# Reordering of the two attention layers' pipeline across ACT, DVE, Pool and PE, with the query copies moved to ACT and the numerator sum moved to other tiles

A Trainium2 kernel in raw Bass, reviewed for correctness before it was run.

## The reference

~~~python
import numpy as np
import jax
import jax.numpy as jnp
def _softmax(x, axis=-1):
    return jax.nn.softmax(x, axis=axis)
def _gelu(x):
    return jax.nn.gelu(x, approximate=True)
def _silu(x):
    return jax.nn.silu(x)
def _sigmoid(x):
    return jax.nn.sigmoid(x)
def _layernorm(x, axis=-1, eps=1e-05):
    m = jnp.mean(x, axis=axis, keepdims=True)
    v = jnp.var(x, axis=axis, keepdims=True)
    return (x - m) / jnp.sqrt(v + eps)
def _scatter_add(tgt, idx, src, axis=0):
    return tgt.at[idx].add(src)
def _segment_sum(src, seg, n):
    return jax.ops.segment_sum(src, seg, n)
kernel_name = 'mk_adj_preln_d4_adj_r2_94daf9'
def setup_inputs(seed: int=0):
    np.random.seed(seed)
    _w = jnp.asarray
    def _rec_inputs():
        import jax
        import jax.numpy as jnp
        _gk = jax.random.key(seed)
        x = -0.0003929 + 0.9999 * jax.random.normal(jax.random.fold_in(_gk, 1), (32, 256, 512), jnp.float32)
        _w = (1.0 + jnp.arange(256, dtype=jnp.float32)) ** (-0.5)
        _w = _w / _w.mean()
        _pij = jnp.clip(0.015625 * _w[:, None] * _w[None, :], 0.0, 1.0)
        _a = jax.random.uniform(jax.random.fold_in(_gk, 2), (256, 256)) < _pij
        _a = jnp.logical_or(_a, jnp.swapaxes(_a, -1, -2))
        _a = jnp.logical_or(_a, jnp.eye(256, dtype=bool))
        _af = _a.astype(jnp.float32)
        _af = _af * jax.random.uniform(jax.random.fold_in(_gk, 3), (256, 256), jnp.float32, 0.05, 0.198159)
        adj = _af
        return (x, adj)
    x, adj = _rec_inputs()
    def _L0_gnn_setup():
        import jax, jax.numpy as jnp
        import numpy as np
        NEG_SLOPE = 0.01
        key = jax.random.key(seed)
        k1, k2, k3, k4, k5 = jax.random.split(key, 5)
        B, C, N, O = (32, 256, 512, 256)
        x = jax.random.normal(k1, (B, C, N), dtype=jnp.float32)
        wq = jax.random.normal(k2, (C,), dtype=jnp.float32) * (1.0 / np.sqrt(C))
        wk = jax.random.normal(k3, (C,), dtype=jnp.float32) * (1.0 / np.sqrt(C))
        wm = jax.random.normal(k4, (O, C), dtype=jnp.float32) * (1.0 / np.sqrt(C))
        bm = jax.random.normal(k5, (O,), dtype=jnp.float32) * 0.01
        return {'x': x, 'wq': wq, 'wk': wk, 'wm': wm, 'bm': bm}
    _L0_gnn_all = _L0_gnn_setup()
    _L0_gnn_in = {k: v for k, v in _L0_gnn_all.items() if k in ('wq', 'wk', 'bm')}
    del _L0_gnn_all
    def _L1_gnn_setup():
        import jax, jax.numpy as jnp
        import numpy as np
        EPS = 1e-08
        def _row_stochastic_causal(A, causal_mask):
            A = A * causal_mask
            deg = jnp.maximum(A.sum(axis=-1, keepdims=True), EPS)
            return A / deg
        key = jax.random.key(seed)
        k = jax.random.split(key, 5)
        B, N, D = (4, 1024, 512)
        s = 1.0 / np.sqrt(D)
        h = jax.random.normal(k[0], (B, N, D), dtype=jnp.float32)
        W_lang = jax.random.normal(k[1], (D, D), dtype=jnp.float32) * s
        W_grav = jax.random.normal(k[2], (D, D), dtype=jnp.float32) * s
        W_V = jax.random.normal(k[3], (D, D), dtype=jnp.float32) * s
        W_O = jax.random.normal(k[4], (D, D), dtype=jnp.float32) * s
        causal_mask = jnp.tril(jnp.ones((N, N), dtype=jnp.float32))
        gate_logit = jnp.zeros((), jnp.float32)
        log_sigma = jnp.zeros((), jnp.float32)
        return {'h': h, 'causal_mask': causal_mask, 'W_lang': W_lang, 'W_grav': W_grav, 'W_V': W_V, 'W_O': W_O, 'gate_logit': gate_logit, 'log_sigma': log_sigma}
    _L1_gnn_all = _L1_gnn_setup()
    _L1_gnn_in = {k: v for k, v in _L1_gnn_all.items() if k in ('W_lang', 'W_grav', 'W_V', 'W_O', 'gate_logit', 'log_sigma')}
    del _L1_gnn_all
    def _L2_gnn_setup():
        import jax, jax.numpy as jnp
        import numpy as np
        DIM = 199
        K_HOP = 3
        def _khop_support(n, k):
            A = np.eye(n, dtype=np.float64)
            idx = np.arange(n)
            A[idx, (idx + 1) % n] = 1.0
            A[(idx + 1) % n, idx] = 1.0
            S = np.linalg.matrix_power(A, k)
            return (S > 0).astype(np.float32)
        key = jax.random.key(seed)
        kx, kk = jax.random.split(key)
        batch, n, f = (128, DIM, 512)
        x = jax.random.normal(kx, (batch, n, f), dtype=jnp.float32)
        support = jnp.asarray(_khop_support(n, K_HOP))
        limit = float(np.sqrt(6.0 / (n + n)))
        kernel = jax.random.uniform(kk, (n, n), minval=-limit, maxval=limit, dtype=jnp.float32)
        bias = jnp.zeros((f,), dtype=jnp.float32)
        return {'x': x, 'support': support, 'kernel': kernel, 'bias': bias}
    _L2_gnn_all = _L2_gnn_setup()
    _L2_gnn_in = {k: v for k, v in _L2_gnn_all.items() if k in ('bias',)}
    del _L2_gnn_all
    def _L3_gnn_setup():
        import jax, jax.numpy as jnp
        import numpy as np
        NEG_SLOPE = 0.01
        key = jax.random.key(seed)
        k1, k2, k3, k4, k5 = jax.random.split(key, 5)
        B, C, N, O = (32, 256, 512, 256)
        x = jax.random.normal(k1, (B, C, N), dtype=jnp.float32)
        wq = jax.random.normal(k2, (C,), dtype=jnp.float32) * (1.0 / np.sqrt(C))
        wk = jax.random.normal(k3, (C,), dtype=jnp.float32) * (1.0 / np.sqrt(C))
        wm = jax.random.normal(k4, (O, C), dtype=jnp.float32) * (1.0 / np.sqrt(C))
        bm = jax.random.normal(k5, (O,), dtype=jnp.float32) * 0.01
        return {'x': x, 'wq': wq, 'wk': wk, 'wm': wm, 'bm': bm}
    _L3_gnn_all = _L3_gnn_setup()
    _L3_gnn_in = {k: v for k, v in _L3_gnn_all.items() if k in ('wq', 'wk', 'bm')}
    del _L3_gnn_all
    return {'x': x, 'adj': adj, 'L0_gnn_wq': _L0_gnn_in['wq'], 'L0_gnn_wk': _L0_gnn_in['wk'], 'L0_gnn_bm': _L0_gnn_in['bm'], 'L1_gnn_W_lang': _L1_gnn_in['W_lang'], 'L1_gnn_W_grav': _L1_gnn_in['W_grav'], 'L1_gnn_W_V': _L1_gnn_in['W_V'], 'L1_gnn_W_O': _L1_gnn_in['W_O'], 'L1_gnn_gate_logit': _L1_gnn_in['gate_logit'], 'L1_gnn_log_sigma': _L1_gnn_in['log_sigma'], 'L2_gnn_bias': _L2_gnn_in['bias'], 'L3_gnn_wq': _L3_gnn_in['wq'], 'L3_gnn_wk': _L3_gnn_in['wk'], 'L3_gnn_bm': _L3_gnn_in['bm']}
def reference(x, adj, L0_gnn_wq, L0_gnn_wk, L0_gnn_bm, L1_gnn_W_lang, L1_gnn_W_grav, L1_gnn_W_V, L1_gnn_W_O, L1_gnn_gate_logit, L1_gnn_log_sigma, L2_gnn_bias, L3_gnn_wq, L3_gnn_wk, L3_gnn_bm):
    import jax
    import jax.numpy as jnp
    def _L0_gnn_ref(x, wq, wk, wm, bm):
        import jax, jax.numpy as jnp
        import numpy as np
        NEG_SLOPE = 0.01
        q = jnp.einsum('c,bcn->bn', wq, x)
        k = jnp.einsum('c,bcn->bn', wk, x)
        scores = q[:, None, :] + k[:, :, None]
        scores = jnp.where(scores > 0, scores, NEG_SLOPE * scores)
        att = jax.nn.softmax(scores, axis=-1)
        agg = jnp.einsum('bcn,bmn->bcm', x, att)
        out = jnp.einsum('oc,bcm->bom', wm, agg) + bm[None, :, None]
        return jax.nn.relu(out)
    def _L1_gnn_ref(h, causal_mask, W_lang, W_grav, W_V, W_O, gate_logit, log_sigma):
        import jax, jax.numpy as jnp
        import numpy as np
        EPS = 1e-08
        def _row_stochastic_causal(A, causal_mask):
            A = A * causal_mask
            deg = jnp.maximum(A.sum(axis=-1, keepdims=True), EPS)
            return A / deg
        z_l = jnp.einsum('bnd,ed->bne', h, W_lang)
        z_g = jnp.einsum('bnd,ed->bne', h, W_grav)
        v = jnp.einsum('bnd,ed->bne', h, W_V)
        N = h.shape[-2]
        not_eye = 1.0 - jnp.eye(N, dtype=h.dtype)
        zn = z_l / jnp.maximum(jnp.linalg.norm(z_l, axis=-1, keepdims=True), EPS)
        A_l = jnp.maximum(jnp.einsum('bnd,bmd->bnm', zn, zn), 0.0) * not_eye
        sq = jnp.sum(z_g * z_g, axis=-1, keepdims=True)
        d2 = jnp.maximum(sq + jnp.swapaxes(sq, -1, -2) - 2.0 * jnp.einsum('bnd,bmd->bnm', z_g, z_g), 0.0)
        sigma = jnp.exp(log_sigma)
        A_g = jnp.exp(-d2 / (2.0 * sigma * sigma)) * not_eye
        K_l = _row_stochastic_causal(A_l, causal_mask)
        K_g = _row_stochastic_causal(A_g, causal_mask)
        w_l = jax.nn.sigmoid(gate_logit)
        K = w_l * K_l + (1.0 - w_l) * K_g
        out = jnp.einsum('bnm,bmd->bnd', K, v)
        return jnp.einsum('bnd,ed->bne', out, W_O)
    def _L2_gnn_ref(x, support, kernel, bias):
        import jax, jax.numpy as jnp
        import numpy as np
        DIM = 199
        K_HOP = 3
        def _khop_support(n, k):
            A = np.eye(n, dtype=np.float64)
            idx = np.arange(n)
            A[idx, (idx + 1) % n] = 1.0
            A[(idx + 1) % n, idx] = 1.0
            S = np.linalg.matrix_power(A, k)
            return (S > 0).astype(np.float32)
        W = support * kernel
        out = jnp.einsum('bnf,nm->bmf', x, W)
        out = out + bias
        return out
    def _L3_gnn_ref(x, wq, wk, wm, bm):
        import jax, jax.numpy as jnp
        import numpy as np
        NEG_SLOPE = 0.01
        q = jnp.einsum('c,bcn->bn', wq, x)
        k = jnp.einsum('c,bcn->bn', wk, x)
        scores = q[:, None, :] + k[:, :, None]
        scores = jnp.where(scores > 0, scores, NEG_SLOPE * scores)
        att = jax.nn.softmax(scores, axis=-1)
        agg = jnp.einsum('bcn,bmn->bcm', x, att)
        out = jnp.einsum('oc,bcm->bom', wm, agg) + bm[None, :, None]
        return jax.nn.relu(out)
    h = jnp.maximum(_layernorm(x, axis=-1), 0.0)
    x = x + _L0_gnn_ref(h, L0_gnn_wq, L0_gnn_wk, adj, L0_gnn_bm)
    h = jnp.maximum(_layernorm(x, axis=-1), 0.0)
    x = x + _L1_gnn_ref(h, adj, L1_gnn_W_lang, L1_gnn_W_grav, L1_gnn_W_V, L1_gnn_W_O, L1_gnn_gate_logit, L1_gnn_log_sigma)
    h = jnp.maximum(_layernorm(x, axis=-1), 0.0)
    x = x + _L2_gnn_ref(h, adj, adj, L2_gnn_bias)
    h = jnp.maximum(_layernorm(x, axis=-1), 0.0)
    x = x + _L3_gnn_ref(h, L3_gnn_wq, L3_gnn_wk, adj, L3_gnn_bm)
    return x
_drawn_inputs = setup_inputs
def setup_inputs(seed=0):
    import zlib
    import numpy as np
    out = dict(_drawn_inputs(seed))
    spreads = {'L2_gnn_bias': (0.0, 0.1)}
    factors = {'L0_gnn_wq': 8.0,
     'L0_gnn_wk': 8.0,
     'L0_gnn_bm': 8.0,
     'L1_gnn_W_lang': 7.162,
     'L3_gnn_wq': 8.0,
     'L3_gnn_wk': 8.0,
     'L3_gnn_bm': 8.0}
    for name, (base, spread) in spreads.items():
        noise = np.random.default_rng([zlib.crc32(name.encode()), seed]).standard_normal(out[name].shape)
        drawn = base * np.exp(spread * noise) if base else spread * noise
        out[name] = jnp.asarray(drawn.astype(out[name].dtype))
    for name, factor in factors.items():
        out[name] = (out[name] * factor).astype(out[name].dtype)
    return out
~~~

## The kernel before

This version passed the check below.

Parts that the change does not touch are left out, as marked.

~~~python
from contextlib import ExitStack
import concourse.bass as bass
from concourse import mybir
F32 = mybir.dt.float32
F32R = mybir.dt.float32r
ALU = mybir.AluOpType
ACT = mybir.ActivationFunctionType
AX = mybir.AxisListType
P = 128
LN_EPS = 1e-5
NORM_EPS = 1e-8
SLOPE = 0.01
FIRST_LOOPED = 4
SMALL_LOADS = 10
def emit(nc, x, adj, wq0, wk0, bm0, w_lang, w_grav, w_v, w_o, gate, log_sigma, bias2, wq3, wk3, bm3, out):
    B, C, N = x.shape
    CT = C // P
    NT = N // P
    D = N
    DT = D // P
    YC = C + 2
    assert B % 2 == 0 and B > FIRST_LOOPED and NT == 4 and CT == 2
# ... lines 23 to 25 left out
    with ctx:
        def sb(name, shape, dt=F32):
            return ctx.enter_context(nc.sbuf_tensor(name, shape, dt))
        def ps(name, shape):
            return ctx.enter_context(nc.psum_tensor(name, shape, F32))
# ... lines 31 to 60 left out
        y = [split(f"y{a}", [P, NT, C]) for a in range(2)]
        q_col = sb("q_col", [P, 2, NT])
        q_max1 = sb("q_max1", [P, 2])
        q_max = sb("q_max", [P, 2])
# ... lines 65 to 69 left out
        v_row = sb("v_row", [P, N])
        e_full = sb("e_full", [P, NT, N])
        e_sum = sb("e_sum", [P, N])
        e_hl = [split(f"e{a}", [P, NT, N]) for a in range(2)]
        rec = sb("rec", [P, N])
        o_buf = sb("o_buf", [P, 2, CT, N])
        h_t = split("h_t", [P, DT, C])
        z_l = split("z_l", [P, DT, C])
# ... lines 78 to 92 left out
        weight = sb("weight", [P, 2 * CT])
        room = [x_a[:, :, :, :].rearrange("p a t n -> p (a t) n"), o_buf[:, :, :, :].rearrange("p a t n -> p (a t) n")]
        adj_in = norm[:, 0, :].rearrange("p (t c) -> p t c", t=CT)
        w_o_t = e_full
        w2_full = mix_l
        ps_a = ps("ps_a", [P, 2, 512])
# ... lines 99 to 101 left out
        ps_7 = ps("ps_7", [P, 512])
        ps_y = [ps_a, ps_c]
        ps_keys = [ps_7, ps_6]
        ps_sums = ps_6
# ... lines 106 to 115 left out
        def one(name):
            return ctx.enter_context(nc.semaphore(name))
# ... lines 118 to 167 left out
        zg_lo = one("zg_lo")
        x1_done = one("x1_done")
        x2_done = one("x2_done")
        x_bias = one("x_bias")
# ... lines 172 to 174 left out
        pool_go = one("pool_go")
        y_done = by_attention("y_done")
        keys_done = by_attention("keys_done")
        sums_done = by_attention("sums_done")
        o_done = by_attention("o_done")
        q_read = by_attention("q_read")
        q_maxed = by_attention("q_maxed")
        q_all = by_attention("q_all")
        q_subbed = by_attention("q_subbed")
        exp_q_done = by_attention("exp_q_done")
        y_hi_01 = by_attention("y_hi_01")
# ... lines 186 to 195 left out
        e_lo_01 = by_attention("e_lo_01")
        e_lo_23 = by_attention("e_lo_23")
        e_pairs = by_attention("e_pairs")
        e_summed = by_attention("e_summed")
        log_sum = by_attention("log_sum")
        rec_done = by_attention("rec_done")
        o_scaled = by_attention("o_scaled")
        o_relu = by_attention("o_relu")
        stats_done = by_layer("stats_done")
        mean_var_done = by_layer("mean_var_done")
# ... lines 206 to 222 left out
        def later(e):
            return not isinstance(e, int) or e > 0
        def other_e_used(eng, a, e, step):
            if a == 1 and exists(e + 2):
                eng.wait_ge(step[0], e + 3)
# ... lines 228 to 235 left out
        def _(sp):
# ... lines 237 to 248 left out
            def body(b, k, turn):
                next_k, next_turn = (1, turn) if k == 0 else (0, turn + 1)
                if exists(b + 1):
                    if later(b):
                        sp.wait_ge(x2_done, b)
                    else:
                        sp.wait_ge(setup_pe, 7)
                    sp.dma_start(x_a[:, next_k, :, :], x_view[b + 1]).then_inc(loaded[next_k], 16)
                if exists(b - 2):
                    sp.wait_ge(x4_done, b - 1)
                    sp.dma_start(out_view[b - 2], o_buf[:, 1, :, :]).then_inc(stored, 16)
            steps(sp, body)
            sp.wait_ge(stored, 16 * B)
        @block.tensor
        def _(pe):
            def passes(out, left, right, start, stop):
                nc.tensor.matmul(out, left[0], right[0], start=start, stop=False, skip_group_check=True)
                nc.tensor.matmul(out, left[0], right[1], start=False, stop=False, skip_group_check=True)
                return nc.tensor.matmul(out, left[1], right[0], start=False, stop=stop, skip_group_check=True)
            def transposed(bank_pair, w, half):
                for q in range(2):
                    for t in range(DT):
                        c = (2 * half + q) * P
                        last = nc.tensor.transpose(bank_pair[:, q, t * P:(t + 1) * P], w[:, t, c:c + P], ident[:, :])
                return last
            def setup():
# ... lines 275 to 295 left out
                pe.wait_ge(setup_lo, 5)
                for half, pair in ((0, ps_a), (1, ps_b)):
                    for q in range(2):
                        c = (2 * half + q) * P
                        for t in range(DT):
                            last = nc.tensor.matmul(pair[:, q, :], room[1][:, t, c:c + P], w_o_t[:, t, :],
                                                    start=(t == 0), stop=(t == DT - 1))
                    last.then_inc(setup_pe, 1)
            def project(a, e):
                h = (h_a, h_b)[a]
                pe.wait_ge(h_lo[(0, 3)[a]], e + 1)
                if a == 0 and later(e):
                    pe.wait_ge(zl_lo, e)
                if a == 1 and exists(e + 2):
                    pe.wait_ge(y_lo[0], e + 3)
                elif a == 1 and exists(e + 1):
                    pe.wait_ge(zg_lo, e + 2)
                elif a == 1:
                    pe.wait_ge(o_scaled[1], e)
                for n in range(NT):
                    if a == 0 and n == 2 and later(e):
                        pe.wait_ge(zg_lo, e)
                    for t in range(CT):
                        last = passes(ps_y[n // 2][:, n % 2, 0:YC],
                                      [x[:, t, n * P:(n + 1) * P] for x in h], [w[:, t, :] for w in wy],
                                      t == 0, t == CT - 1)
                last.then_inc(y_done[a], 1)
                if a == 0 and later(e - 1):
                    pe.wait_ge(kt_lo, e - 1)
                if a == 1 and later(e):
                    pe.wait_ge(log_sum[1], e)
                for t in range(CT):
                    last = passes(ps_keys[a][:, :], [w[:, t, :] for w in wk_rep[a]], [x[:, t, :] for x in h],
                                  t == 0, t == CT - 1)
                last.then_inc(keys_done[a], 1)
            def attend(a, e):
                pe.wait_ge(y_lo[a], e + 1)
                if a == 0 and later(e - 1):
                    pe.wait_ge(y_lo[1], e - 1)
                for o, half in (((0, 0), (1, 0), (0, 1), (1, 1)) if a == 0 else ((0, 0), (0, 1), (1, 0), (1, 1))):
                    pe.wait_ge((e_lo_01, e_lo_23)[half][a], e + 1)
                    if a == 1 and half == 0 and exists(e + 1):
                        pe.wait_ge(pv_lo[o], e + 2)
                    for n in (2 * half, 2 * half + 1):
                        last = passes(ps_o[a][:, o, :], [v[:, n, o * P:(o + 1) * P] for v in y[a]],
                                      [v[:, n, :] for v in e_hl[a]], n == 0, n == NT - 1)
                    if o == 0 and half == 1:
                        pe.wait_ge(e_summed[a], e + 1)
                        if a == 0 and later(e - 1):
                            pe.wait_ge(row_clamped[1], e - 1)
                        elif a == 0 and later(e):
                            pe.wait_ge(log_sum[0], e)
                        if a == 1 and exists(e + 2):
                            pe.wait_ge(log_sum[0], e + 3)
                        nc.tensor.matmul(ps_sums[:, :], ones[:, :], e_sum[:, :], start=True,
                                         stop=True).then_inc(sums_done[a], 1)
                last.then_inc(o_done[a], 1)
            def grams(e):
                pe.wait_ge(zg_lo, e + 1)
                if later(e):
                    pe.wait_ge(x3_done, e)
                for gram, z in ((gram_l, z_l), (gram_g, z_g)):
                    for n in range(CT):
                        for t in range(DT):
                            last = passes(gram[:, n, :], [v[:, t, n * P:(n + 1) * P] for v in z],
                                          [v[:, t, :] for v in z], n == 0 and t == 0, t == DT - 1)
                last.then_inc(gram_done, 1)
            def add_lengths(e):
# ... lines 364 to 443 left out
                    pe.wait_ge(ht_lo, b + 1)
                    if later(b - 1):
                        pe.wait_ge(o_scaled[1], b - 1)
                    elif later(b):
                        pe.wait_ge(pv_lo[1], b)
                    z_of(ps_zl, lang_t, zl_done)
                    z_of(ps_zg, grav_t, zg_done)
                if exists(b - 1):
                    fixed(b - 1)
            setup()
            steps(pe, body)
        @block.scalar
        def _(act):
            def setup():
                nc.scalar.preload_act_table_set("natural_log_exp_and_others")
                act.wait_ge(setup_load[0], SMALL_LOADS * 16)
                nc.scalar.activation(scal[:, 2:3], scal[:, 1:2], ACT.Exp, scale=-2.0)
                nc.scalar.activation(scal[:, 3:4], scal[:, 0:1], ACT.Exp, scale=-1.0)
                nc.scalar.copy(wqk[0][:, :, :, :], wqk_col[:, :, :, :]).then_inc(setup_scal, 1)
                act.wait_ge(setup_pe, 1)
                nc.scalar.copy(wy[0][:, :, 0:C], ps_6[:, :].rearrange("p (t c) -> p t c", t=CT)).then_inc(setup_hi, 1)
                for n in range(8):
                    act.wait_ge(setup_pe, n + 2)
                    rows = slice(2 * (n % 2), 2 * (n % 2) + 2)
                    target = (lang_t[0], grav_t[0], w_o_t, vo_t[0])[n // 2]
                    source = (ps_a, ps_b, ps_c, ps_a, ps_b, ps_c, ps_a, ps_b)[n]
                    nc.scalar.copy(target[:, rows, :], source[:, :, :]).then_inc(setup_hi, 1)
            def y_high(a, e):
                act.wait_ge(q_read[a], e + 1)
                if later(e):
                    act.wait_ge(o_done[a], e)
                nc.scalar.copy(y[a][0][:, 0:2, :], ps_y[0][:, :, 0:C]).then_inc(y_hi_01[a], 1)
                nc.scalar.copy(y[a][0][:, 2:4, :], ps_y[1][:, :, 0:C]).then_inc(y_hi_23[a], 1)
            def exponentials(a, e):
                act.wait_ge(q_subbed[a], e + 1)
                if later(e):
                    act.wait_ge(e_23[a], e)
                nc.scalar.activation(exp_q[:, a, :], q_sub[:, a, :], ACT.Exp).then_inc(exp_q_done[a], 1)
                act.wait_ge(keys_done[a], e + 1)
                other_e_used(act, a, e, e_23)
                nc.scalar.activation(u_row[:, :], ps_keys[a][:, :], ACT.Relu, bias=q_min[:, a:a + 1], scale=-1.0)
                nc.scalar.activation(v_row[:, :], ps_keys[a][:, :], ACT.Relu,
                                     bias=q_max[:, a:a + 1]).then_inc(row_clamped[a], 1)
                act.wait_ge(row_clamped[a], e + 1)
                nc.scalar.activation(u_row[:, :], u_row[:, :], ACT.Exp, scale=SLOPE - 1.0).then_inc(row_exped[a], 1)
                other_e_used(act, a, e, e_summed)
                other_e_used(act, a, e, e_lo_23)
                for n in range(NT):
                    nc.scalar.activation(e_full[:, n, :], v_row[:, :], ACT.Exp, bias=q_slope[:, a, n:n + 1],
                                         scale=SLOPE - 1.0).then_inc(e_v[a], 1)
            def value_high(n, e):
                act.wait_ge(pv_done[n], e + 1)
                nc.scalar.copy(pv[0][:, n, :], ps_a[:, n, :]).then_inc(pv_hi[n], 1)
            def e_high_01(a, e):
                act.wait_ge(e_01[a], e + 1)
                nc.scalar.copy(e_hl[a][0][:, 0:2, :], e_full[:, 0:2, :]).then_inc(e_hi_01[a], 1)
            def e_high_23(a, e):
                act.wait_ge(e_23[a], e + 1)
                nc.scalar.copy(e_hl[a][0][:, 2:4, :], e_full[:, 2:4, :]).then_inc(e_hi_23[a], 1)
            def inverse_sums(a, e):
                act.wait_ge(sums_done[a], e + 1)
                if a == 0 and later(e - 2):
                    act.wait_ge(o_scaled[1], e - 2)
                elif a == 0 and later(e):
                    act.wait_ge(o_scaled[0], e)
                if a == 1 and exists(e + 2):
                    act.wait_ge(o_scaled[0], e + 3)
                elif a == 1 and later(e):
                    act.wait_ge(o_scaled[1], e)
                nc.scalar.activation(rec[:, :], ps_sums[:, :], ACT.Ln).then_inc(log_sum[a], 1)
                act.wait_ge(log_sum[a], e + 1)
                nc.scalar.activation(rec[:, :], rec[:, :], ACT.Exp, scale=-1.0).then_inc(rec_done[a], 1)
            def biased_relu(a, e):
                act.wait_ge(o_scaled[a], e + 1)
                for o in range(CT):
                    last = nc.scalar.activation(o_buf[:, a, o, :], o_buf[:, a, o, :], ACT.Relu,
                                                bias=bm_col[:, a, o:o + 1])
                last.then_inc(o_relu[a], 1)
            def h_high(layer, e):
                act.wait_ge(norm_done[layer], e + 1)
                if layer == 0 and later(e):
                    act.wait_ge(keys_done[0], e)
                if layer == 2 and later(e):
                    act.wait_ge(keys_done[1], e)
                if layer == 3:
                    act.wait_ge(l2_done, e + 1)
                h = h_a if layer == 0 else h_b
                nc.scalar.activation(h[0][:, :, :], norm[:, :, :], ACT.Relu).then_inc(h_hi[layer], 1)
            def body(b, k, turn):
                if exists(b):
                    y_high(0, b)
                if exists(b - 2):
                    h_high(3, b - 2)
                if exists(b):
                    exponentials(0, b)
                    e_high_01(0, b)
                if exists(b - 2):
                    y_high(1, b - 2)
                if exists(b):
                    e_high_23(0, b)
                if exists(b - 1):
                    act.wait_ge(grav_arg, b)
                    nc.scalar.activation(mix_g[:, :, :], mix_g[:, :, :], ACT.Exp, scale=inv_var).then_inc(grav_exp, 1)
                if exists(b - 1):
                    value_high(0, b - 1)
                if exists(b - 2):
                    exponentials(1, b - 2)
                    e_high_01(1, b - 2)
                    e_high_23(1, b - 2)
                if exists(b):
                    inverse_sums(0, b)
                if exists(b - 1):
                    value_high(1, b - 1)
                if exists(b - 1):
                    act.wait_ge(kt_done, b)
                    nc.scalar.copy(k_t[0], ps_kt).then_inc(kt_hi, 1)
                if exists(b):
                    biased_relu(0, b)
                if exists(b - 2):
                    inverse_sums(1, b - 2)
                if exists(b):
                    act.wait_ge(ht_done, b + 1)
                    if later(b):
                        act.wait_ge(pv_done[1], b)
                    nc.scalar.activation(h_t[0][:, :, :], ps_ht, ACT.Relu).then_inc(ht_hi, 1)
                if exists(b - 2):
                    biased_relu(1, b - 2)
                if exists(b - 1):
                    h_high(2, b - 1)
                if exists(b):
                    act.wait_ge(zl_done, b + 1)
                    if later(b):
                        act.wait_ge(kp_done, b)
                    nc.scalar.copy(z_l[0][:, :, :], ps_zl).then_inc(zl_hi, 1)
                if exists(b + 1):
                    h_high(0, b + 1)
                if exists(b):
                    act.wait_ge(zg_done, b + 1)
                    nc.scalar.copy(z_g[0][:, :, :], ps_zg).then_inc(zg_hi, 1)
            setup()
            steps(act, body)
        @block.vector
        def _(dve):
            def low(out_lo, full, hi):
                return nc.vector.tensor_tensor(out_lo, full, hi.bitcast(F32), ALU.subtract)
            def setup():
# ... lines 590 to 592 left out
                dve.wait_ge(setup_ident, 2)
                nc.vector.tensor_scalar(off_diag[:, :], ident[:, :], -1.0, 1.0, ALU.mult, ALU.add)
                dve.wait_ge(setup_scal, 1)
                low(wqk[1][:, :, :, :], wqk_col[:, :, :, :], wqk[0][:, :, :, :])
# ... lines 597 to 599 left out
                for a in range(2):
                    for half in range(2):
                        part = wqk[half][:, a, :, :].bitcast(F32)
                        for t in range(CT):
                            nc.vector.tensor_copy(wk_rep[a][half][:, t, :], part[:, 1, t:t + 1].to_broadcast([P, P]))
                            nc.vector.tensor_copy(wy[half][:, t, C + a:C + a + 1], part[:, 0, t:t + 1])
                nc.vector.tensor_tensor(w2_full[:, :, :], adj_in, adj_in, ALU.mult)
                for t in range(CT):
                    for c in range(CT):
                        block_of = lambda m: m[:, t, c * P:(c + 1) * P]
                        if t == c:
                            last = nc.vector.tensor_tensor(block_of(adj_off), block_of(adj_in), off_diag[:, :], ALU.mult)
                        else:
                            last = nc.vector.tensor_copy(block_of(adj_off), block_of(adj_in))
                last.then_inc(setup_dve, 1)
                dve.wait_ge(setup_dve, 2)
                nc.vector.tensor_scalar(weight[:, CT:2 * CT], w_l.to_broadcast([P, CT]), -1.0, 1.0, ALU.mult, ALU.add)
                nc.vector.tensor_copy(w2[0][:, :, :], w2_full[:, :, :]).then_inc(setup_dve, 1)
                dve.wait_ge(setup_dve, 3)
# ... lines 619 to 640 left out
                if layer == 3 and exists(e + 2):
                    dve.wait_ge(h_lo[0], e + 3)
                elif layer == 3:
                    dve.wait_ge(h_lo[2], e + 1)
                if layer == 1 and later(e - 1):
                    dve.wait_ge(h_lo[3], e - 1)
                elif layer == 1:
                    dve.wait_ge(h_lo[0], e + 1)
                if layer == 2 and exists(e + 1):
                    dve.wait_ge(ht_done, e + 2)
                elif layer == 2:
                    dve.wait_ge(h_lo[3], e)
                if layer == 0 and later(e - 1):
                    dve.wait_ge(h_lo[2], e - 1)
                elif layer == 0 and later(e):
                    dve.wait_ge(h_lo[0], e)
                for t in range(CT):
                    last = nc.vector.tensor_scalar(norm[:, t, :], x_in[:, t, :], mean_var[:, layer, t, 0:1],
                                                   rstd[:, layer, t:t + 1], ALU.subtract, ALU.mult)
                last.then_inc(norm_done[layer], 1)
            def h_low(layer, e):
                dve.wait_ge(h_hi[layer], e + 1)
                h = h_a if layer == 0 else h_b
                nc.vector.scalar_tensor_tensor(h[1][:, :, :].rearrange("p t n -> p (t n)"),
                                               norm[:, :, :].rearrange("p t n -> p (t n)"), 0.0,
                                               h[0][:, :, :].bitcast(F32).rearrange("p t n -> p (t n)"),
                                               ALU.max, ALU.subtract).then_inc(h_lo[layer], 1)
            def queries(a, e):
                dve.wait_ge(y_done[a], e + 1)
                if later(e):
                    dve.wait_ge(q_subbed[a], e)
                for g in range(2):
                    last = nc.vector.tensor_copy(q_col[:, a, 2 * g:2 * g + 2], ps_y[g][:, :, C + a])
                last.then_inc(q_read[a], 1)
                dve.wait_ge(q_read[a], e + 1)
                if later(e):
                    dve.wait_ge(q_all[a], e)
                nc.vector.reduce_max(q_max1[:, a:a + 1], q_col[:, a, :], axis=AX.X).then_inc(q_maxed[a], 1)
            def y_low(a, e):
                dve.wait_ge(y_hi_01[a], e + 1)
                low(y[a][1][:, 0:2, :], ps_y[0][:, :, 0:C], y[a][0][:, 0:2, :]).then_inc(y_lo_01[a], 1)
                dve.wait_ge(y_hi_23[a], e + 1)
                low(y[a][1][:, 2:4, :], ps_y[1][:, :, 0:C], y[a][0][:, 2:4, :]).then_inc(y_lo[a], 1)
            def shift_queries(a, e):
                dve.wait_ge(q_all[a], e + 1)
                if later(e):
                    dve.wait_ge(exp_q_done[a], e)
                    dve.wait_ge(row_clamped[a], e)
                    dve.wait_ge(e_v[a], NT * e)
                nc.vector.tensor_scalar(q_min[:, a:a + 1], q_max[:, a:a + 1], -1.0, None, ALU.mult)
                nc.vector.tensor_scalar(q_sub[:, a, :], q_col[:, a, :], q_max[:, a:a + 1], None, ALU.subtract)
                nc.vector.tensor_scalar(q_slope[:, a, :], q_col[:, a, :], q_max[:, a:a + 1], SLOPE, ALU.subtract,
                                        ALU.mult).then_inc(q_subbed[a], 1)
            def numerators(half, a, e):
                dve.wait_ge(exp_q_done[a], e + 1)
                dve.wait_ge(row_exped[a], e + 1)
                for n in (2 * half, 2 * half + 1):
                    dve.wait_ge(e_v[a], NT * e + n + 1)
                    last = nc.vector.scalar_tensor_tensor(e_full[:, n, :], u_row[:, :], exp_q[:, a, n:n + 1],
                                                          e_full[:, n, :], ALU.mult, ALU.max)
                last.then_inc((e_01, e_23)[half][a], 1)
            def e_low(a, e):
                dve.wait_ge(e_hi_23[a], e + 1)
                low(e_hl[a][1][:, 2:4, :], e_full[:, 2:4, :], e_hl[a][0][:, 2:4, :]).then_inc(e_lo_23[a], 1)
            def value_low(n, e):
                dve.wait_ge(pv_hi[n], e + 1)
                low(pv[1][:, n, :], ps_a[:, n, :], pv[0][:, n, :]).then_inc(pv_lo[n], 1)
# ... lines 708 to 731 left out
            def gravity(e):
# ... lines 733 to 735 left out
                for n in range(CT):
                    last = nc.vector.tensor_scalar(mix_g[:, n, :], gram_g[:, n, :], half_sq[:, n:n + 1], 0.0,
                                                   ALU.add, ALU.min)
                last.then_inc(grav_arg, 1)
            def mixing_kernels(e):
# ... lines 741 to 757 left out
                last.then_inc(mixed_g, 1)
            def mixing_sum(e):
                dve.wait_ge(mixed_g, e + 1)
                nc.vector.tensor_tensor(degree[:, 0:CT], degree[:, 0:CT], inv_norm[:, :], ALU.mult).then_inc(degrees, 1)
# ... lines 762 to 772 left out
                for n in range(CT):
                    last = nc.vector.scalar_tensor_tensor(mix_l[:, n, :], mix_l[:, n, :], coef[:, n:n + 1],
                                                          mix_g[:, n, :], ALU.mult, ALU.add)
                last.then_inc(k_done, 1)
            def scale_out(a, e):
                dve.wait_ge(rec_done[a], e + 1)
                dve.wait_ge(o_done[a], e + 1)
                if a == 0 and later(e):
                    dve.wait_ge(x1_done, e)
                if a == 1 and later(e):
                    dve.wait_ge(stored, 16 * e)
                nc.vector.tensor_tensor(o_buf[:, a, :, :], ps_o[a][:, :, :],
                                        rec[:, :].unsqueeze(1).to_broadcast([P, CT, N]), ALU.mult).then_inc(o_scaled[a], 1)
            def body(b, k, turn):
                x_now, x_other = x_a[:, k, :, :], x_a[:, 1 - k, :, :]
                x_b_old, x_b_last = x_b[:, k, :, :], x_b[:, 1 - k, :, :]
                if exists(b - 2):
                    dve.wait_ge(l2_done, b - 1)
                    dve.wait_ge(x_bias, b - 1)
                    nc.vector.tensor_tensor(x_b_old, x_b_old, ps_b[:, :, :], ALU.add).then_inc(x3_done, 1)
                    dve.wait_ge(x3_done, b - 1)
                    norm_stats(3, b - 2, x_b_old)
                if exists(b):
                    queries(0, b)
                if exists(b - 2):
                    normalise(3, b - 2, x_b_old)
                if exists(b):
                    y_low(0, b)
                if exists(b - 2):
                    h_low(3, b - 2)
                if exists(b):
                    shift_queries(0, b)
                if exists(b - 1):
                    gram_diagonals(b - 1)
                if exists(b):
                    numerators(0, 0, b)
                if exists(b - 1):
                    inverse_norms(b - 1)
                if exists(b - 2):
                    queries(1, b - 2)
                if exists(b):
                    numerators(1, 0, b)
                if exists(b - 2):
                    y_low(1, b - 2)
                    shift_queries(1, b - 2)
                if exists(b):
                    e_low(0, b)
                if exists(b - 1):
                    gravity(b - 1)
                if exists(b - 1):
                    mixing_kernels(b - 1)
                if exists(b - 2):
                    numerators(0, 1, b - 2)
                    numerators(1, 1, b - 2)
                if exists(b - 1):
                    value_low(0, b - 1)
                    mixing_sum(b - 1)
                if exists(b - 2):
                    e_low(1, b - 2)
                if exists(b):
                    scale_out(0, b)
                if exists(b - 1):
                    value_low(1, b - 1)
                    dve.wait_ge(kt_hi, b)
                    low(k_t[1], ps_kt, k_t[0]).then_inc(kt_lo, 1)
                if exists(b):
                    dve.wait_ge(o_relu[0], b + 1)
                    nc.vector.tensor_tensor(x_now, x_now, o_buf[:, 0, :, :], ALU.add).then_inc(x1_done, 1)
                    dve.wait_ge(x1_done, b + 1)
                    norm_stats(1, b, x_now)
                    normalise(1, b, x_now)
                if exists(b - 2):
                    scale_out(1, b - 2)
                if exists(b):
                    dve.wait_ge(ht_hi, b + 1)
                    nc.vector.scalar_tensor_tensor(h_t[1][:, :, :].rearrange("p t c -> p (t c)"),
                                                   ps_c[:, :, :].rearrange("p q c -> p (q c)"), 0.0,
                                                   h_t[0][:, :, :].bitcast(F32).rearrange("p t c -> p (t c)"),
                                                   ALU.max, ALU.subtract).then_inc(ht_lo, 1)
                if exists(b - 1):
                    dve.wait_ge(kp_done, b)
                    if later(b - 2):
                        dve.wait_ge(x4_done, b - 2)
                    nc.vector.tensor_tensor(x_b_last, x_other, ps_b[:, :, :], ALU.add).then_inc(x2_done, 1)
                    dve.wait_ge(x2_done, b)
                    norm_stats(2, b - 1, x_b_last)
                    normalise(2, b - 1, x_b_last)
                if exists(b + 1):
                    next_k, next_turn = (1, turn) if k == 0 else (0, turn + 1)
                    dve.wait_ge(loaded[next_k], 16 * next_turn + 16)
                    norm_stats(0, b + 1, x_other)
                if exists(b - 1):
                    h_low(2, b - 1)
                if exists(b + 1):
                    normalise(0, b + 1, x_other)
                if exists(b):
# ... lines 869 to 872 left out
                if exists(b):
                    dve.wait_ge(zg_hi, b + 1)
                    low(z_g[1][:, :, :], ps_zg, z_g[0][:, :, :]).then_inc(zg_lo, 1)
            setup()
            steps(dve, body)
        @block.gpsimd
        def _(pool):
            def setup():
                nc.gpsimd.memset(ident[:, :], 0.0).then_inc(setup_ident, 1)
                pool.wait_ge(setup_ident, 1)
                nc.gpsimd.affine_select(out=ident[:, :], in_=ident[:, :], compare_op=ALU.not_equal, fill=1.0,
                                        base=0, pattern=[[-1, P]], channel_multiplier=1).then_inc(setup_ident, 1)
                pool.wait_ge(setup_const, 1)
                pool.wait_ge(setup_load[0], SMALL_LOADS * 16)
            def largest_query(a, e):
                pool.wait_ge(q_maxed[a], e + 1)
                if later(e):
                    pool.wait_ge(row_clamped[a], e)
                    pool.wait_ge(q_subbed[a], e)
                pool.sem_inc(pool_go, 1)
                nc.gpsimd.partition_all_reduce(q_max[:, a:a + 1], q_max1[:, a:a + 1], P, bass.bass_isa.ReduceOp.max).then_inc(q_all[a], 1)
            def e_low(a, e):
                pool.wait_ge(e_hi_01[a], e + 1)
                nc.gpsimd.tensor_tensor(e_hl[a][1][:, 0:2, :], e_full[:, 0:2, :], e_hl[a][0][:, 0:2, :].bitcast(F32),
                                        ALU.subtract).then_inc(e_lo_01[a], 1)
            def sum_numerators(a, e):
                pool.wait_ge(e_23[a], e + 1)
                pool.wait_ge(e_lo_01[a], e + 1)
                nc.gpsimd.tensor_tensor(e_full[:, 0:2, :], e_full[:, 0:2, :], e_full[:, 2:4, :],
                                        ALU.add).then_inc(e_pairs[a], 1)
                pool.wait_ge(e_pairs[a], e + 1)
                other_e_used(pool, a, e, sums_done)
                nc.gpsimd.tensor_tensor(e_sum[:, :], e_full[:, 0, :], e_full[:, 1, :], ALU.add).then_inc(e_summed[a], 1)
            def deviation(layer, e):
                pool.wait_ge(mean_var_done[layer], e + 1)
                if later(e):
                    pool.wait_ge(rstd_done[layer], e)
                nc.gpsimd.tensor_tensor(var_eps[:, layer, :], mean_var[:, layer, :, 1], eps_col[:, :],
                                        ALU.add).then_inc(var_eps_done[layer], 1)
                pool.wait_ge(var_eps_done[layer], e + 1)
                if later(e):
                    pool.wait_ge(norm_done[layer], e)
                nc.gpsimd.tensor_tensor(rstd[:, layer, :], var_eps[:, layer, :], mhalf_col[:, :],
                                        ALU.pow).then_inc(rstd_done[layer], 1)
            def body(b, k, turn):
                if exists(b - 2):
                    deviation(3, b - 2)
                if exists(b):
                    largest_query(0, b)
                if exists(b - 1):
                    pool.wait_ge(norm_clamped, b)
                    if later(b - 1):
                        pool.wait_ge(degrees, b - 1)
                    nc.gpsimd.tensor_tensor(inv_norm[:, :], norm2[:, :], mhalf_col[:, :], ALU.pow).then_inc(norm_inv, 1)
                if exists(b - 2):
                    largest_query(1, b - 2)
                if exists(b):
                    e_low(0, b)
                    sum_numerators(0, b)
                if exists(b - 2):
                    e_low(1, b - 2)
# ... lines 934 to 936 left out
                if exists(b - 2):
                    pool.wait_ge(o_relu[1], b - 1)
                    nc.gpsimd.tensor_tensor(o_buf[:, 1, :, :], o_buf[:, 1, :, :], x_b[:, k, :, :], ALU.add).then_inc(x4_done, 1)
                if exists(b - 1):
                    deviation(2, b - 1)
                if exists(b + 1):
                    deviation(0, b + 1)
                if exists(b - 1):
                    pool.wait_ge(norm_done[2], b)
                    for t in range(CT):
                        last = nc.gpsimd.tensor_tensor(x_b[:, 1 - k, t, :], x_b[:, 1 - k, t, :], bias_row[:, :], ALU.add)
                    last.then_inc(x_bias, 1)
            setup()
            steps(pool, body)
_INPUTS = ["x", "adj", "L0_gnn_wq", "L0_gnn_wk", "L0_gnn_bm", "L1_gnn_W_lang", "L1_gnn_W_grav", "L1_gnn_W_V",
           "L1_gnn_W_O", "L1_gnn_gate_logit", "L1_gnn_log_sigma", "L2_gnn_bias", "L3_gnn_wq", "L3_gnn_wk", "L3_gnn_bm"]
def kernel(**inputs):
# ... lines 954 to 958 left out
    for name in _INPUTS:
# ... lines 960 to 963 left out
        args.append(nc.dram_tensor(f"in_{name}", a.shape, mybir.dt.from_np(a.dtype), kind="ExternalInput").ap())
    out = nc.dram_tensor("out", arrays["in_x"].shape, F32, kind="ExternalOutput").ap()
# ... lines 966 to 969 left out
~~~

## The change

The change shortens the critical path of each pipelined step. The query columns are copied out of PSUM by ACT instead of DVE, and the slope exponentials become their own function, so that layer 3's exponentials can start earlier. Pool folds the numerator pairs into `e_full[:, 2:4, :]`, which frees the first two tiles sooner for the other attention. The output scaling and ReLU of attention 0 move ahead of the second half of attention 1, its residual add moves ahead of `e_low(1, b - 2)`, and both attentions use the same half-by-half matmul order.

~~~diff
--- before.py
+++ after.py
@@ -331,9 +331,9 @@
             def attend(a, e):
                 pe.wait_ge(y_lo[a], e + 1)
                 if a == 0 and later(e - 1):
                     pe.wait_ge(y_lo[1], e - 1)
-                for o, half in (((0, 0), (1, 0), (0, 1), (1, 1)) if a == 0 else ((0, 0), (0, 1), (1, 0), (1, 1))):
+                for o, half in ((0, 0), (1, 0), (0, 1), (1, 1)):
                     pe.wait_ge((e_lo_01, e_lo_23)[half][a], e + 1)
                     if a == 1 and half == 0 and exists(e + 1):
                         pe.wait_ge(pv_lo[o], e + 2)
                     for n in (2 * half, 2 * half + 1):
@@ -468,11 +468,15 @@
                     target = (lang_t[0], grav_t[0], w_o_t, vo_t[0])[n // 2]
                     source = (ps_a, ps_b, ps_c, ps_a, ps_b, ps_c, ps_a, ps_b)[n]
                     nc.scalar.copy(target[:, rows, :], source[:, :, :]).then_inc(setup_hi, 1)
             def y_high(a, e):
-                act.wait_ge(q_read[a], e + 1)
-                if later(e):
+                act.wait_ge(y_done[a], e + 1)
+                if later(e):
+                    act.wait_ge(q_subbed[a], e)
                     act.wait_ge(o_done[a], e)
+                for g in range(2):
+                    last = nc.scalar.copy(q_col[:, a, 2 * g:2 * g + 2], ps_y[g][:, :, C + a])
+                last.then_inc(q_read[a], 1)
                 nc.scalar.copy(y[a][0][:, 0:2, :], ps_y[0][:, :, 0:C]).then_inc(y_hi_01[a], 1)
                 nc.scalar.copy(y[a][0][:, 2:4, :], ps_y[1][:, :, 0:C]).then_inc(y_hi_23[a], 1)
             def exponentials(a, e):
                 act.wait_ge(q_subbed[a], e + 1)
@@ -485,11 +489,13 @@
                 nc.scalar.activation(v_row[:, :], ps_keys[a][:, :], ACT.Relu,
                                      bias=q_max[:, a:a + 1]).then_inc(row_clamped[a], 1)
                 act.wait_ge(row_clamped[a], e + 1)
                 nc.scalar.activation(u_row[:, :], u_row[:, :], ACT.Exp, scale=SLOPE - 1.0).then_inc(row_exped[a], 1)
-                other_e_used(act, a, e, e_summed)
-                other_e_used(act, a, e, e_lo_23)
+            def slope_exponentials(a, e):
+                other_e_used(act, a, e, e_pairs)
                 for n in range(NT):
+                    if n == 2:
+                        other_e_used(act, a, e, e_summed)
                     nc.scalar.activation(e_full[:, n, :], v_row[:, :], ACT.Exp, bias=q_slope[:, a, n:n + 1],
                                          scale=SLOPE - 1.0).then_inc(e_v[a], 1)
             def value_high(n, e):
                 act.wait_ge(pv_done[n], e + 1)
@@ -535,31 +541,34 @@
                 if exists(b - 2):
                     h_high(3, b - 2)
                 if exists(b):
                     exponentials(0, b)
+                    slope_exponentials(0, b)
+                if exists(b - 2):
+                    y_high(1, b - 2)
+                if exists(b):
                     e_high_01(0, b)
-                if exists(b - 2):
-                    y_high(1, b - 2)
-                if exists(b):
                     e_high_23(0, b)
+                if exists(b - 2):
+                    exponentials(1, b - 2)
                 if exists(b - 1):
                     act.wait_ge(grav_arg, b)
                     nc.scalar.activation(mix_g[:, :, :], mix_g[:, :, :], ACT.Exp, scale=inv_var).then_inc(grav_exp, 1)
                 if exists(b - 1):
                     value_high(0, b - 1)
                 if exists(b - 2):
-                    exponentials(1, b - 2)
+                    slope_exponentials(1, b - 2)
                     e_high_01(1, b - 2)
+                if exists(b):
+                    inverse_sums(0, b)
+                    biased_relu(0, b)
+                if exists(b - 1):
+                    value_high(1, b - 1)
+                if exists(b - 2):
                     e_high_23(1, b - 2)
-                if exists(b):
-                    inverse_sums(0, b)
-                if exists(b - 1):
-                    value_high(1, b - 1)
                 if exists(b - 1):
                     act.wait_ge(kt_done, b)
                     nc.scalar.copy(k_t[0], ps_kt).then_inc(kt_hi, 1)
-                if exists(b):
-                    biased_relu(0, b)
                 if exists(b - 2):
                     inverse_sums(1, b - 2)
                 if exists(b):
                     act.wait_ge(ht_done, b + 1)
@@ -665,14 +674,8 @@
                                                norm[:, :, :].rearrange("p t n -> p (t n)"), 0.0,
                                                h[0][:, :, :].bitcast(F32).rearrange("p t n -> p (t n)"),
                                                ALU.max, ALU.subtract).then_inc(h_lo[layer], 1)
             def queries(a, e):
-                dve.wait_ge(y_done[a], e + 1)
-                if later(e):
-                    dve.wait_ge(q_subbed[a], e)
-                for g in range(2):
-                    last = nc.vector.tensor_copy(q_col[:, a, 2 * g:2 * g + 2], ps_y[g][:, :, C + a])
-                last.then_inc(q_read[a], 1)
                 dve.wait_ge(q_read[a], e + 1)
                 if later(e):
                     dve.wait_ge(q_all[a], e)
                 nc.vector.reduce_max(q_max1[:, a:a + 1], q_col[:, a, :], axis=AX.X).then_inc(q_maxed[a], 1)
@@ -809,36 +812,38 @@
                 if exists(b - 1):
                     inverse_norms(b - 1)
                 if exists(b - 2):
                     queries(1, b - 2)
+                    y_low(1, b - 2)
                 if exists(b):
                     numerators(1, 0, b)
                 if exists(b - 2):
-                    y_low(1, b - 2)
                     shift_queries(1, b - 2)
                 if exists(b):
                     e_low(0, b)
                 if exists(b - 1):
                     gravity(b - 1)
                 if exists(b - 1):
                     mixing_kernels(b - 1)
+                    value_low(0, b - 1)
                 if exists(b - 2):
                     numerators(0, 1, b - 2)
+                if exists(b - 1):
+                    mixing_sum(b - 1)
+                if exists(b):
+                    scale_out(0, b)
+                if exists(b - 2):
                     numerators(1, 1, b - 2)
-                if exists(b - 1):
-                    value_low(0, b - 1)
-                    mixing_sum(b - 1)
+                if exists(b):
+                    dve.wait_ge(o_relu[0], b + 1)
+                    nc.vector.tensor_tensor(x_now, x_now, o_buf[:, 0, :, :], ALU.add).then_inc(x1_done, 1)
+                if exists(b - 1):
+                    value_low(1, b - 1)
                 if exists(b - 2):
                     e_low(1, b - 2)
-                if exists(b):
-                    scale_out(0, b)
-                if exists(b - 1):
-                    value_low(1, b - 1)
                     dve.wait_ge(kt_hi, b)
                     low(k_t[1], ps_kt, k_t[0]).then_inc(kt_lo, 1)
                 if exists(b):
-                    dve.wait_ge(o_relu[0], b + 1)
-                    nc.vector.tensor_tensor(x_now, x_now, o_buf[:, 0, :, :], ALU.add).then_inc(x1_done, 1)
                     dve.wait_ge(x1_done, b + 1)
                     norm_stats(1, b, x_now)
                     normalise(1, b, x_now)
                 if exists(b - 2):
@@ -897,13 +902,14 @@
                                         ALU.subtract).then_inc(e_lo_01[a], 1)
             def sum_numerators(a, e):
                 pool.wait_ge(e_23[a], e + 1)
                 pool.wait_ge(e_lo_01[a], e + 1)
-                nc.gpsimd.tensor_tensor(e_full[:, 0:2, :], e_full[:, 0:2, :], e_full[:, 2:4, :],
+                pool.wait_ge(e_lo_23[a], e + 1)
+                nc.gpsimd.tensor_tensor(e_full[:, 2:4, :], e_full[:, 0:2, :], e_full[:, 2:4, :],
                                         ALU.add).then_inc(e_pairs[a], 1)
                 pool.wait_ge(e_pairs[a], e + 1)
                 other_e_used(pool, a, e, sums_done)
-                nc.gpsimd.tensor_tensor(e_sum[:, :], e_full[:, 0, :], e_full[:, 1, :], ALU.add).then_inc(e_summed[a], 1)
+                nc.gpsimd.tensor_tensor(e_sum[:, :], e_full[:, 2, :], e_full[:, 3, :], ALU.add).then_inc(e_summed[a], 1)
             def deviation(layer, e):
                 pool.wait_ge(mean_var_done[layer], e + 1)
                 if later(e):
                     pool.wait_ge(rstd_done[layer], e)
~~~

## The check

The check is the build for the chip, then a run in the instruction-level simulator with its race detector on. The run must end, and the outputs must be finite and agree with the reference within bounds. The ways it can end:

A. it passes
B. a data race: two accesses to the same memory (SBUF, PSUM or DRAM) that nothing orders, a PSUM bank conflict among them
C. a semaphore race: a wait that different increments can meet, or an increment or clear that is not ordered with a wait and can change what the wait sees
D. deadlock or hang: instructions wait on each other for ever, whether the build finds the cycle, the simulator stops, or the run times out
E. NaN or inf turns up in an output or on the way
F. wrong values: finite, but they differ from the reference by more than the check allows
G. a read of memory that was never written or still holds another tile's data, or an access out of bounds
H. the build refuses the kernel: no space, an operand or instruction that the hardware rules do not allow, or a check of the builder such as low-precision accumulation
I. the chip stops the program with an error

## The review, before the run

The trips run over `b` with attention 0 on element `b`, the grams and mixing of layer 1 and the matmuls of layer 2 on `b - 1`, and attention 1 (layer 3) on `b - 2`. `exists` guards the ends: `out_view[b - 2]` under `exists(b - 2)` shows that it is false for a negative element, and false past B - 1.

**Guards in the reordered DVE body (least trust).** Before the change, `value_low(1, b - 1)`, `dve.wait_ge(kt_hi, b)` and `low(k_t[1], ps_kt, k_t[0]).then_inc(kt_lo, 1)` all stood under `if exists(b - 1):`. Now `value_low(1, b - 1)` has its own guard. The `kt_hi` wait and the `k_t[1]` write follow `e_low(1, b - 2)` under `if exists(b - 2):`. ACT still makes `k_t[0]` under `if exists(b - 1):`.

- b = 0: neither side runs, as before.
- b = 1: ACT copies `k_t[0]` and `kt_hi` becomes 1. On DVE `exists(-1)` is false, so `k_t[1]` is not written and `kt_lo` stays 0.
- Later in b = 1, DVE reaches `dve.wait_ge(kp_done, b)` under `exists(b - 1)`. The product behind `kp_done` takes both halves of `k_t`. Its PE code is not shown, but it likely waits for `kt_lo` to reach 1, to be ordered after the write of `k_t[1]`.
- PE therefore waits for DVE's `kt_lo`, whose first increment is at b = 2, and DVE waits for PE's `kp_done` at b = 1. Neither can move.
- `project(0, 2)` also waits for `kt_lo` at 1 or more, because `later(e - 1)` holds there.
- The last trip fails on visible lines alone. At b = B + 1, `exists(B - 1)` is true and DVE waits for `kt_hi` at B + 1. ACT increments it only for b = 1 to B, so the value ends at B.

**q_col.** ACT writes it after `y_done[a]` and after `q_subbed[a]` at e, which follows the last readers of the previous element. DVE's `reduce_max` waits for `q_read`. `shift_queries` waits for `q_all`, which follows `q_maxed`. Safe.

**ps_y banks.** ACT now makes both reads. `y_low` reads `ps_y[0]` only after `y_hi_01`, while ACT reads `ps_y[1]`; these are different banks. Safe.

**e_full.** Tiles 0 and 1 are overwritten after `e_pairs`, which follows `e_lo_01` and the pair read. Pool overwrites tiles 2 and 3 only after the new `pool.wait_ge(e_lo_23[a], e + 1)`. The next writer of those tiles waits for `e_summed` at n == 2. Safe, assuming the part of `other_e_used` left out handles a = 0 as the earlier version did.

**u_row, v_row.** `exponentials(1, b - 2)` waits for `e_23[0]` at b + 1, which implies that every slope exponential of attention 0 has finished. Nothing writes `v_row` between `exponentials(1, ...)` and `slope_exponentials(1, ...)`.

**rec and o_buf.** `inverse_sums(0, b)` keeps its waits on `o_scaled`. `biased_relu(0, b)` waits for `o_scaled[0]`, and the residual add waits for `o_relu[0]`. Safe.

**attend(1).** The (1, 0) product now comes second and waits for `pv_lo[1]` at b. DVE's `value_low(1, b - 1)` comes before `scale_out(1, b - 2)`, which waits for `o_done[1]`, so that wait closes no cycle in a middle trip. The two `o` accumulations are in different banks, so interleaving them keeps their start flags apart.

**New cross-engine order in a middle trip.** DVE runs `numerators(0, 1, ...)` before `scale_out(0, b)`. ACT runs `e_high_01(1, ...)`, which needs only that first half, before `inverse_sums(0, b)`. No cycle there.

**Numerics and shapes.** The sum adds the same pairs into different tiles, and the copied query columns have the same shape. No change in values.

The remaining suspicion cannot be closed: the `k_t[1]` step is missing from trip 1, and its extra wait in trip B + 1 can never be met.

Chances: A 1%, B 2%, C 0.5%, D 94%, E 0.5%, F 0.5%, G 1%, H 0.3%, I 0.2%.

Forecast: D

## The result

The version deadlocked.

~~~text
DeadlockException: Deadlock detected!
simulate(): machine quiescent with 11 timeline(s) still parked — deadlock:
  core 0 I-3159: parked on SemWait { wait: SyncWait { sync_type: semaphore, id: 229, ant_name: Some("norm_done_2"), wait_mode: sem_ge_imm, wait_value: Some(1), wait_reg: None }, receive_overhead_ns: 8 }
  core 0 I-3161: parked on DeviceAcquire { device: Engine { engine: Activation, component: WAIT_STAGE }, role: OTHER, parts: DeviceParts { mask: 65535, mode: 0 } }
  core 0 I-4038: parked on SemWait { wait: SyncWait { sync_type: semaphore, id: 114, ant_name: Some("kp_done"), wait_mode: sem_ge_imm, wait_value: Some(1), wait_reg: None }, receive_overhead_ns: 7 }
  core 0 I-4040: parked on DeviceAcquire { device: Engine { engine: DVE, component: WAIT_STAGE }, role: OTHER, parts: DeviceParts { mask: 65535, mode: 0 } }
  core 0 I-4041: parked on DeviceAcquire { device: Engine { engine: DVE, component: WAIT_STAGE }, role: OTHER, parts: DeviceParts { mask: 65535, mode: 0 } }
  core 0 I-4043: parked on DeviceAcquire { device: Engine { engine: DVE, component: WAIT_STAGE }, role: OTHER, parts: DeviceParts { mask: 65535, mode: 0 } }
  core 0 I-543: parked on SemWait { wait: SyncWait { sync_type: semaphore, id: 137, ant_name: Some("kt_lo"), wait_mode: sem_ge_imm, wait_value: Some(1), wait_reg: None }, receive_overhead_ns: 12 }
  core 0 I-5445: parked on SemWait { wait: SyncWait { sync_type: semaphore, id: 217, ant_name: Some("mean_var_done_2"), wait_mode: sem_ge_imm, wait_value: Some(1), wait_reg: None }, receive_overhead_ns: 35 }
  core 0 I-5447: parked on DeviceAcquire { device: Engine { engine: Pool, component: WAIT_STAGE }, role: OTHER, parts: DeviceParts { mask: 65535, mode: 0 } }
  core 0 I-5449: parked on DeviceAcquire { device: Engine { engine: Pool, component: WAIT_STAGE }, role: OTHER, parts: DeviceParts { mask: 65535, mode: 0 } }
  core 0 I-73: parked on SemWait { wait: SyncWait { sync_type: semaphore, id: 149, ant_name: Some("x2_done"), wait_mode: sem_ge_imm, wait_value: Some(1), wait_reg: None }, receive_overhead_ns: 0 }
  Core 0: DVE waits for PE, PE waits for DVE.
  The program has branches, so an instruction said to be still to come may never run.
  Core 0: DVE is stuck at I-4038 (TensorTensor, kernel.py:861): kp_done (Sem114) is 0 and must be >= 1. PE I-555 (Matmult, kernel.py:267) would add 1, but comes 12 instructions after I-543, where PE is stuck; 7 more instructions would add to it.
[cut]
~~~

## The repair

A later version passed the same check. Against the failing version:

~~~diff
--- before.py
+++ after.py
@@ -834,18 +834,19 @@
                 if exists(b - 2):
                     numerators(1, 1, b - 2)
                 if exists(b):
                     dve.wait_ge(o_relu[0], b + 1)
                     nc.vector.tensor_tensor(x_now, x_now, o_buf[:, 0, :, :], ALU.add).then_inc(x1_done, 1)
                 if exists(b - 1):
                     value_low(1, b - 1)
                 if exists(b - 2):
                     e_low(1, b - 2)
+                if exists(b - 1):
                     dve.wait_ge(kt_hi, b)
                     low(k_t[1], ps_kt, k_t[0]).then_inc(kt_lo, 1)
                 if exists(b):
                     dve.wait_ge(x1_done, b + 1)
                     norm_stats(1, b, x_now)
                     normalise(1, b, x_now)
                 if exists(b - 2):
                     scale_out(1, b - 2)
                 if exists(b):
~~~

## Why

**The fault.** The step that makes the low half of `k_t` was left under the wrong guard. In the version that passed, these lines stood under `if exists(b - 1):`:

`dve.wait_ge(kt_hi, b)`
`low(k_t[1], ps_kt, k_t[0]).then_inc(kt_lo, 1)`

The reordering gave `value_low(1, b - 1)` its own guard. The two `k_t` lines came to follow `e_low(1, b - 2)` under `if exists(b - 2):`. Their element is still b - 1: ACT makes `k_t[0]` under `if exists(b - 1):`, and the `kt_hi` wait still counts to `b`.

**The order of events.** At b = 0 neither guard holds. At b = 1, `exists(0)` is true and `exists(-1)` is false. ACT may copy `k_t[0]`, but DVE skips the `k_t[1]` write and `kt_lo` stays at 0.

Further down the same trip DVE reaches `dve.wait_ge(kp_done, b)`, which asks for 1. The tool shows it parked there, at the TensorTensor I-4038. In DVE's code order the first line that can raise `kt_lo` is now in trip 2, after this wait.

On PE the order is I-543 first, parked on `kt_lo` at 1, and then I-555, 12 instructions later, which would add the 1 that DVE needs. So DVE waits for PE's I-555. PE cannot get past I-543 until DVE raises `kt_lo`, and DVE raises it only after the wait it is stuck in.

The PE line that holds this wait is left out. It is not the `kt_lo` wait in `project(0, 2)`, the only one shown that asks for 1. That function first waits for `h_lo[0]` to reach 3. With DVE stuck before `normalise(0, 2)`, the value cannot pass 2.

**The other parked engines** follow from the same stop. The add after the `kp_done` wait would raise `x2_done`, and `norm_stats(2, 0)` and `normalise(2, 0)` come after it. SP waits on `x2_done`, Pool on `mean_var_done_2` and ACT on `norm_done_2`, each at 1.

**The repair.** One line is added: `if exists(b - 1):` before the `kt_hi` wait. It restores the original guard, so `kt_lo` rises in trip 1 and PE can go on.

This is a cure. It puts back the missing write of element 0's low half, and no wait is weakened. It also removes the extra pass at b = B + 1, where DVE would have asked `kt_hi` for B + 1 while ACT raises it only B times. The failing run stopped before that trip, so this second stop was not run.

Every other part of the change stayed in the version that passed: the query copies on ACT, the split `slope_exponentials`, the new ACT and DVE order, `attend`'s single order and Pool's new sum tiles. None of them causes this deadlock.

**Not settled.** The PE lines between I-543 and I-555 are not shown, and the tool's text is cut. That the `kt_lo` wait guards the product counted by `kp_done` is inferred from their order and from the names, since the PE lines that use `k_t` are left out.

## On a chip

The code would hang on a chip as well, because the two waits form a cycle that no timing can break. The Trainium skill's page "Debugging Trainium Hangs" lists an unsatisfiable set of semaphore waits among the causes of a kernel hang, with the execute ending in a timeout. A chip run was not run.

## The review in hindsight

The review was right. The deciding step was to compare the guard of the `k_t[1]` lines with their guard before the change, and then to put b = 1 into it: "On DVE `exists(-1)` is false, so `k_t[1]` is not written and `kt_lo` stays 0." The tool shows the cycle it then derived, DVE on `kp_done` and PE on `kt_lo`, both at 1. It also said plainly that the PE wait was an inference from code not shown, and backed the forecast with the count at b = B + 1, which needs only visible lines.

One supporting point did not come into play in this run. "`project(0, 2)` also waits for `kt_lo` at 1 or more" is true, but PE would stop earlier in that function, at `pe.wait_ge(h_lo[(0, 3)[a]], e + 1)`. The layer 0 `h` of element 2 comes after DVE's blocked point, so `h_lo[0]` cannot reach 3. Without the first stop, that wait would close a cycle of its own: in trip 2 DVE raises `kt_lo` after `numerators(0, 0, 2)`, which needs the keys that PE computes after the wait.

## What to carry to other kernels

When statements of a software pipeline are reordered, check that each one still stands under the guard of the element it works on: a line for element b - 1 belongs under `exists(b - 1)`, whatever its new neighbours use. Put the first and last trips into every moved guard, since in the middle trips all guards hold and the mistake does not show. For each semaphore on such a line, compare the trips in which it is raised with the trips in which others wait for it. A producer that starts one trip late can close a cycle with an engine that waits for the result in the same trip.
